# Rebalancing the FFN gate/up phase: input rounding moved from ScalarE to VectorE, and a third product chunk moved to GpSimd

A Trainium2 kernel in raw Bass, reviewed for correctness before it was run.

## The reference

~~~python
import numpy as np
import jax
import jax.numpy as jnp
def _softmax(x, axis=-1):
    return jax.nn.softmax(x, axis=axis)
def _gelu(x):
    return jax.nn.gelu(x, approximate=True)
def _silu(x):
    return jax.nn.silu(x)
def _sigmoid(x):
    return jax.nn.sigmoid(x)
def _layernorm(x, axis=-1, eps=1e-05):
    m = jnp.mean(x, axis=axis, keepdims=True)
    v = jnp.var(x, axis=axis, keepdims=True)
    return (x - m) / jnp.sqrt(v + eps)
def _scatter_add(tgt, idx, src, axis=0):
    return tgt.at[idx].add(src)
def _segment_sum(src, seg, n):
    return jax.ops.segment_sum(src, seg, n)
kernel_name = 'mk_xattn_ffn_d1_seqx_r4_8b2873'
def setup_inputs(seed: int=0):
    np.random.seed(seed)
    _w = jnp.asarray
    def _rec_inputs():
        import jax
        import jax.numpy as jnp
        _rk = jax.random.key(seed)
        x = 7.22e-05 + 1 * jax.random.normal(jax.random.fold_in(_rk, 1), (32, 128, 256), jnp.float32)
        _lenS = 128 - jax.random.randint(jax.random.fold_in(_rk, 7), (32,), 0, max(1, 128 // 4) + 1, jnp.int32)
        _lenS2 = 128 - jax.random.randint(jax.random.fold_in(_rk, 8), (32,), 0, max(1, 128 // 4) + 1, jnp.int32)
        _ctx_768P = jax.random.normal(jax.random.fold_in(_rk, 11), (32, 16, 192), jnp.float32)
        _ctx_768c = jax.random.dirichlet(jax.random.fold_in(_rk, 511), 0.3 * jnp.ones((16,), jnp.float32), (32, 128))
        _ctx_768t = jnp.einsum('bsk,bkd->bsd', _ctx_768c, _ctx_768P)
        _ctx_768t = _ctx_768t * jax.lax.rsqrt(jnp.mean(jnp.square(_ctx_768t)) + 1e-12) * 0.953939
        ctx_768 = -0.000191848 + 0.999787 * (_ctx_768t + 0.3 * jax.random.normal(jax.random.fold_in(_rk, 611), (32, 128, 192), jnp.float32))
        return (x, ctx_768)
    x, ctx_768 = _rec_inputs()
    def _L0_xattn_setup():
        import jax, jax.numpy as jnp
        import numpy as np
        NUM_HEADS = 16
        CLAMP = 10000.0
        key = jax.random.key(seed)
        ks = jax.random.split(key, 8)
        B, Nq, Nkv, Cq, Ckv = (4, 512, 512, 256, 192)
        s_q = 1.0 / np.sqrt(Cq)
        s_kv = 1.0 / np.sqrt(Ckv)
        return {'query': jax.random.normal(ks[0], (B, Nq, Cq), jnp.float32), 'key_value': jax.random.normal(ks[1], (B, Nkv, Ckv), jnp.float32), 'Wq': jax.random.normal(ks[2], (Cq, Cq), jnp.float32) * s_q, 'bq': jnp.zeros((Cq,), jnp.float32), 'Wk': jax.random.normal(ks[3], (Ckv, Cq), jnp.float32) * s_kv, 'bk': jnp.zeros((Cq,), jnp.float32), 'Wv': jax.random.normal(ks[4], (Ckv, Cq), jnp.float32) * s_kv, 'bv': jnp.zeros((Cq,), jnp.float32), 'Wo': jax.random.normal(ks[5], (Cq, Cq), jnp.float32) * s_q, 'bo': jnp.zeros((Cq,), jnp.float32)}
    _L0_xattn_all = _L0_xattn_setup()
    _L0_xattn_in = {k: v for k, v in _L0_xattn_all.items() if k in ('Wq', 'bq', 'Wk', 'bk', 'Wv', 'bv', 'Wo', 'bo')}
    del _L0_xattn_all
    def _L0_ffn_setup():
        import jax, jax.numpy as jnp
        import numpy as np
        QMAX = 127.0
        def _ste_round(v):
            return v + jax.lax.stop_gradient(jnp.round(v) - v)
        def _act_fake_quant(x, clip_factor):
            scale = jax.nn.sigmoid(clip_factor) * jnp.max(jnp.abs(x)) / QMAX
            return jnp.clip(_ste_round(x / scale), -QMAX - 1.0, QMAX) * scale
        def _weight_fake_quant(w):
            scale = jnp.max(jnp.abs(w), axis=1, keepdims=True) / QMAX
            return jnp.clip(_ste_round(w / scale), -QMAX - 1.0, QMAX) * scale
        key = jax.random.key(seed)
        k1, k2, k3, k4 = jax.random.split(key, 4)
        B, S, H, I = (8, 2048, 256, 704)
        return {'x': jax.random.normal(k1, (B, S, H), dtype=jnp.float32), 'clip_x': jnp.full((1,), 4.0, dtype=jnp.float32), 'clip_down': jnp.full((1,), 4.0, dtype=jnp.float32), 'w_gate': jax.random.normal(k2, (I, H), dtype=jnp.float32) * 0.02, 'w_up': jax.random.normal(k3, (I, H), dtype=jnp.float32) * 0.02, 'w_down': jax.random.normal(k4, (H, I), dtype=jnp.float32) * 0.02}
    _L0_ffn_all = _L0_ffn_setup()
    _L0_ffn_in = {k: v for k, v in _L0_ffn_all.items() if k in ('clip_x', 'clip_down', 'w_gate', 'w_up', 'w_down')}
    del _L0_ffn_all
    return {'x': x, 'ctx_768': ctx_768, 'L0_xattn_Wq': _L0_xattn_in['Wq'], 'L0_xattn_bq': _L0_xattn_in['bq'], 'L0_xattn_Wk': _L0_xattn_in['Wk'], 'L0_xattn_bk': _L0_xattn_in['bk'], 'L0_xattn_Wv': _L0_xattn_in['Wv'], 'L0_xattn_bv': _L0_xattn_in['bv'], 'L0_xattn_Wo': _L0_xattn_in['Wo'], 'L0_xattn_bo': _L0_xattn_in['bo'], 'L0_ffn_clip_x': _L0_ffn_in['clip_x'], 'L0_ffn_clip_down': _L0_ffn_in['clip_down'], 'L0_ffn_w_gate': _L0_ffn_in['w_gate'], 'L0_ffn_w_up': _L0_ffn_in['w_up'], 'L0_ffn_w_down': _L0_ffn_in['w_down']}
def reference(x, ctx_768, L0_xattn_Wq, L0_xattn_bq, L0_xattn_Wk, L0_xattn_bk, L0_xattn_Wv, L0_xattn_bv, L0_xattn_Wo, L0_xattn_bo, L0_ffn_clip_x, L0_ffn_clip_down, L0_ffn_w_gate, L0_ffn_w_up, L0_ffn_w_down):
    import jax
    import jax.numpy as jnp
    def _L0_xattn_ref(query, key_value, Wq, bq, Wk, bk, Wv, bv, Wo, bo):
        import jax, jax.numpy as jnp
        import numpy as np
        NUM_HEADS = 16
        CLAMP = 10000.0
        B, Nq, Cq = query.shape
        Nkv = key_value.shape[1]
        H = NUM_HEADS
        D = Cq // H
        scale = D ** (-0.5)
        q = (query @ Wq + bq).reshape(B, Nq, H, D).transpose(0, 2, 1, 3)
        k = (key_value @ Wk + bk).reshape(B, Nkv, H, D).transpose(0, 2, 1, 3)
        v = (key_value @ Wv + bv).reshape(B, Nkv, H, D).transpose(0, 2, 1, 3)
        attn = jnp.einsum('bhqd,bhkd->bhqk', q, k) * scale
        attn = jnp.clip(attn, -CLAMP, CLAMP)
        attn = jax.nn.softmax(attn, axis=-1)
        attn = jnp.where(jnp.any(jnp.isnan(attn)), jnp.asarray(1.0 / Nkv, attn.dtype), attn)
        x = jnp.einsum('bhqk,bhkd->bqhd', attn, v).reshape(B, Nq, Cq)
        return x @ Wo + bo
    def _L0_ffn_ref(x, clip_x, clip_down, w_gate, w_up, w_down):
        import jax, jax.numpy as jnp
        import numpy as np
        QMAX = 127.0
        def _ste_round(v):
            return v + jax.lax.stop_gradient(jnp.round(v) - v)
        def _act_fake_quant(x, clip_factor):
            scale = jax.nn.sigmoid(clip_factor) * jnp.max(jnp.abs(x)) / QMAX
            return jnp.clip(_ste_round(x / scale), -QMAX - 1.0, QMAX) * scale
        def _weight_fake_quant(w):
            scale = jnp.max(jnp.abs(w), axis=1, keepdims=True) / QMAX
            return jnp.clip(_ste_round(w / scale), -QMAX - 1.0, QMAX) * scale
        xq = _act_fake_quant(x, clip_x[0])
        gate = jnp.einsum('bsh,ih->bsi', xq, _weight_fake_quant(w_gate))
        up = jnp.einsum('bsh,ih->bsi', xq, _weight_fake_quant(w_up))
        h = _act_fake_quant(jax.nn.silu(gate) * up, clip_down[0])
        return jnp.einsum('bsi,hi->bsh', h, _weight_fake_quant(w_down))
    x = x + _L0_xattn_ref(_layernorm(x, axis=-1), ctx_768, L0_xattn_Wq, L0_xattn_bq, L0_xattn_Wk, L0_xattn_bk, L0_xattn_Wv, L0_xattn_bv, L0_xattn_Wo, L0_xattn_bo)
    x = x + _L0_ffn_ref(_layernorm(x, axis=-1), L0_ffn_clip_x, L0_ffn_clip_down, L0_ffn_w_gate, L0_ffn_w_up, L0_ffn_w_down)
    return x
_drawn_inputs = setup_inputs
def setup_inputs(seed=0):
    import zlib
    import numpy as np
    out = dict(_drawn_inputs(seed))
    spreads = {'L0_xattn_bq': (0.0, 0.394),
     'L0_xattn_bk': (0.0, 0.8),
     'L0_xattn_bv': (0.0, 0.1),
     'L0_xattn_bo': (0.0, 0.1)}
    factors = {}
    for name, (base, spread) in spreads.items():
        noise = np.random.default_rng([zlib.crc32(name.encode()), seed]).standard_normal(out[name].shape)
        drawn = base * np.exp(spread * noise) if base else spread * noise
        out[name] = jnp.asarray(drawn.astype(out[name].dtype))
    for name, factor in factors.items():
        out[name] = (out[name] * factor).astype(out[name].dtype)
    return out
~~~

## The kernel before

This version passed the check below.

Parts that the change does not touch are left out, as marked.

~~~python
from contextlib import ExitStack
import concourse.bass as bass
from concourse import mybir
F32 = mybir.dt.float32
BF16 = mybir.dt.bfloat16
ALU = mybir.AluOpType
ACT = mybir.ActivationFunctionType
AX = mybir.AxisListType
P = 128
B, S, C = 32, 128, 256
CK = 192
CK2 = CK - P
H, D = 16, 16
I = 704
M6 = 6
LASTM = I - 5 * P
KC = C // P
CLAMP = 10000.0
QMAX = 127.0
EPS = 1e-5
ROUND = 12582912.0
G = 4
GT = G * P
NG = B // G
FIRST, LAST = 3, 28
class Ix:
# ... lines 27 to 37 left out
    def count(self, per=1, more=1):
        k = per * self.c + more
        return k if self.i is None else self.i * (2 * per) + k
    def pair_count(self, per, more=0):
        k = per * (self.c // 2) + more
        return k if self.i is None else self.i * per + k
    def of(self, ap, width=1):
        if self.i is None:
            return ap[:, self.c * width:(self.c + 1) * width]
# ... lines 47 to 69 left out
def xattn_ffn(nc, x, ctxT, Wq, Wk, Wv, Wo, vectors, w_gate, w_up, w_down, consts, out):
    with ExitStack() as stack:
        def sb(name, shape, dt=F32):
            return stack.enter_context(nc.sbuf_tensor(name, shape, dt))
        def pb(name, shape, dt=F32):
            return stack.enter_context(nc.psum_tensor(name, shape, dt))
        def sem(name):
            return stack.enter_context(nc.semaphore(name))
        X = sb("X", [P, B, C])
# ... lines 79 to 90 left out
        Z = sb("Z", [P, B, C])
        ZMAX = sb("ZMAX", [P, B])
        down_diag = sb("down_diag", [P, KC, P])
        wgT = sb("wgT", [P, KC, M6 * P], BF16)
        wuT = sb("wuT", [P, KC, M6 * P], BF16)
        wdT = sb("wdT", [P, M6, C], BF16)
        wscale = sb("wscale", [P, 3, M6])
        winv = sb("winv", [P, 3, M6])
        small = sb("small", [P, 16])
        round_sb = sb("round_sb", [P, 1])
        eps_sb = sb("eps_sb", [P, 1])
        minus_round = sb("minus_round", [P, 1])
        wdrow = sb("wdrow", [P, C])
        gate_scale = sb("gate_scale", [P, M6])
        up_scale = sb("up_scale", [P, M6])
        hs = sb("hs", [P, M6])
        HMAX = sb("HMAX", [P, NG, 5])
        HMAX5 = sb("HMAX5", [P, NG // 2])
        ps_s = pb("ps_s", [P, 2, 512])
        ps_t = [pb(f"ps_t{k}", [P, 512]) for k in range(2)]
        ps_o = pb("ps_o", [P, 512])
        ps_m = [pb(f"ps_m{k}", [P, 512]) for k in range(3)]
        s = {n: sem(n) for n in (
            "consts_in vectors_in wk_in wq_in wv_in wo_in ctx0_in ctx1_in x0_in x1_in ffnw_in out0_done out1_done "
            "pe_s pe_t pe_pv pe_k pe_xt pe_v pe_ot pe_q pe_at pe_wo "
            "dve_init dve_max dve_m dve_sub dve_min dve_rc dve_attn dve_x1 dve_st1 dve_st2 dve_mv1 dve_mv2 "
            "dve_zmax dve_small dve_w dve_wscale dve_wq dve_part dve_scales dve_xc dve_h dve_hs dve_hmax dve_h2 dve_h5 "
            "dve_hq dve_y "
            "act_exp act_o act_kt act_xt act_v act_at act_q act_misc act_wT act_xr act_xqT act_silu act_silu5 "
            "act_up act_h1 "
            "pool_init pool_wover pool_km pool_eps1 pool_rs1 pool_xc pool_xh pool_bo pool_eps2 pool_rs2 pool_zc pool_z "
            "pool_h pool_y "
            "pe_small pe_wT pe_xqT pe_gate pe_up pe_y").split()}
        with ExitStack() as phase_a:
            def sba(name, shape, dt=F32):
                return phase_a.enter_context(nc.sbuf_tensor(name, shape, dt))
            ctx = [sba(f"ctx{k}", [P, 2, S]) for k in range(2)]
            wq = sba("wq", [P, KC, C])
            wk = sba("wk", [P, 2, C])
            wv = sba("wv", [P, 2, C])
            wo = sba("wo", [P, KC, C])
# ... lines 132 to 151 left out
            attn = sba("attn", [P, H, D])
            attnT = sba("attnT", [P, KC, P])
            wg_f = sba("wg_f", [P, M6, C])
            wu_f = sba("wu_f", [P, M6, C])
            wd_f = sba("wd_f", [P, KC, M6 * P])
            wg_q = sba("wg_q", [P, M6, C], BF16)
            wu_q = sba("wu_q", [P, M6, C], BF16)
            wd_q = sba("wd_q", [P, KC, M6 * P], BF16)
        Hb = sb("Hb", [P, NG, 5, GT])
        Hb5 = sb("Hb5", [P, NG // 2, GT])
        xs = [sb(f"xs{k}", [P, G, C]) for k in range(2)]
        xqT = [sb(f"xqT{k}", [P, KC, GT], BF16) for k in range(2)]
        upc = [sb(f"upc{k}", [P, GT]) for k in range(2)]
        hq = [sb(f"hq{k}", [P, 5, GT], BF16) for k in range(2)]
        hq5 = sb("hq5", [P, GT], BF16)
        y = [[sb(f"y{k}{h}", [P, 2, C]) for h in range(2)] for k in range(2)]
        PIECES = [[("K", 1, "act_kt"), ("Q", 1, "act_q")],
                  [("XT", 1, "act_xt"), ("V", 0, "act_v"), ("AT", -2, "act_at")],
                  [("OT", -2, "dve_attn"), ("WO", -2, "dve_x1")]]
        block = stack.enter_context(nc.Block())
        def ffn_loads(eng):
            for w_dram, w_sb in ((w_gate, wg_f), (w_up, wu_f)):
                eng.dma_start(w_sb[:, 0:5, :], w_dram[0:5 * P, :].rearrange("(m p) c -> p m c", p=P)) \
                   .then_inc(s["ffnw_in"], 16)
                for half in (0, LASTM):
                    eng.dma_start(w_sb[half:half + LASTM, 5, :], w_dram[5 * P:I, :]) \
                       .then_inc(s["ffnw_in"], 16)
            wd = w_down.rearrange("(k p) i -> p k i", p=P)
            eng.dma_start(wd_f[:, :, 0:I], wd).then_inc(s["ffnw_in"], 16)
            eng.dma_start(wd_f[:, :, I:I + LASTM], wd[:, :, 5 * P:I]).then_inc(s["ffnw_in"], 16)
        def half_of(g, ap):
            if g.i is None:
                return ap[:, g.c // 2:g.c // 2 + 1]
            return ap[:, bass.ds(g.i + g.c // 2, 1)]
        WEIGHT_CHUNKS = [[(kind, m) for m in ms] for kind in range(3) for ms in ((0, 1, 2, 3), (4, 5))]
        WEIGHT_PARTS = ((0, 1, 2, 3), (4, 5))
        GP_CHUNKS = (1, 3)
        def spread_max(eng, earlier):
            eng.wait_ge(s["dve_part"], earlier + 1)
            eng.transpose(ps_o[0:1, 256:256 + P], small[:, 0:1], ident[:, :]).then_inc(s["pe_small"], 1)
            eng.wait_ge(s["dve_part"], earlier + 2)
            eng.matmul(ps_o[:, 384:385], ones[0:1, :], small[0:1, 1:2],
                       start=True, stop=True).then_inc(s["pe_small"], 1)
        NINIT = 7
        @block.sync
        def _(eng):
            def load_x(b):
                wait(eng, s[f"x{b.par}_in"], (b - 2).pair_count(16, 16))
                eng.dma_start(b.of(X), b.rows(x).rearrange("o t c -> t o c")).then_inc(s[f"x{b.par}_in"], 16)
            def load_ctx(b):
                wait(eng, s["pe_v"], (b - 2).count())
# ... lines 203 to 221 left out
            for par in range(2):
                eng.wait_ge(s[f"out{par}_done"], 32 * (NG // 2))
        @block.tensor
        def _(eng):
# ... lines 226 to 229 left out
            def bank_free(b, chain, at):
                step = b
                while True:
# ... lines 233 to 238 left out
                    if step.i is not None or idx.there():
                        wait(eng, s[chain[at][2]], idx.count())
                        return
            def project(b, kind, bank):
                if kind == "K":
                    eng.wait_ge(s[f"ctx{b.par}_in"], b.pair_count(32, 32))
                    for c in range(KC):
                        eng.matmul(bank[:, c * P:(c + 1) * P], wk[:, 0, c * P:(c + 1) * P],
# ... lines 247 to 261 left out
                if kind == "Q":
                    if b.i is None and b.c == 0:
                        eng.wait_ge(s["wq_in"], 16)
                    wait(eng, s["act_xt"], b.count())
                    for c in range(KC):
                        for k in range(KC):
# ... lines 268 to 270 left out
                if kind == "OT":
                    wait(eng, s["act_o"], b.count())
                    for w in range(4):
                        mm = eng.transpose(bank[:, w * P:(w + 1) * P], oT[:, w, :], ident[:, :])
# ... lines 275 to 281 left out
                if kind == "WO":
                    if b.i is None and b.c == 0:
                        eng.wait_ge(s["wo_in"], 16)
                    wait(eng, s["act_at"], b.count())
                    for k in range(KC):
                        mm = eng.matmul(bank[:, 0:C], attnT[:, k, :], wo[:, k, :],
# ... lines 288 to 295 left out
            def scores(b, c):
                if not b.there():
                    return
                if c == 0:
                    wait(eng, s["pool_km"], b.count())
                    wait(eng, s["act_q"], b.count())
                wait(eng, s["dve_sub"], b.count(2, c))
                for half in range(2):
# ... lines 304 to 307 left out
            def turn(b, c, half):
                if not b.there():
                    return
                wait(eng, s["dve_sub"], b.count(2, 1 + c))
                wait(eng, s["act_exp"], b.count(4, 2 * c + half - 1))
                for j in range(4):
                    mm = eng.transpose(ps_t[half][:, j * P:(j + 1) * P], sp[c][:, half, j * P:(j + 1) * P],
                                       ident[:, :])
                mm.then_inc(s["pe_t"], 1)
            def weigh(b, c, half):
                if not b.there():
                    return
                if c == 0 and half == 0:
                    wait(eng, s["act_v"], b.count())
                    wait(eng, s["act_o"], (b - 1).count())
                wait(eng, s["dve_min"], b.count(4, 2 * c + half + 1))
                w = 2 * c + half
# ... lines 325 to 328 left out
            def turn_weights(part):
                if part == 0:
                    eng.wait_ge(s["act_exp"], 4 * B)
                    eng.wait_ge(s["dve_wq"], 3)
                    eng.wait_ge(s["dve_wscale"], 4)
                for n in WEIGHT_PARTS[part]:
                    bank = ps_t[n % 2][:, :].bitcast(BF16)
                    if n >= 2:
                        eng.wait_ge(s["act_wT"], n - 1)
                    for at, (kind, m) in enumerate(WEIGHT_CHUNKS[n]):
                        for k in range(KC):
# ... lines 340 to 343 left out
                if part == 0:
                    eng.wait_ge(s["act_o"], B)
                    for k in range(KC):
                        mm = eng.matmul(ps_o[:, k * P:(k + 1) * P], ones[:, :], down_diag[:, k, :],
# ... lines 348 to 375 left out
            spread_max(eng, 0)
            def turn_x(g, k):
                if not g.there():
                    return
                if k == 0:
                    wait(eng, s["dve_xc"], g.count())
                wait(eng, s["act_xqT"], (g - 1).count(2, k + 1))
                for t in range(G):
                    mm = eng.transpose((ps_o, ps_m[2])[k][:, t * P:(t + 1) * P],
                                       xs[g.par][:, t, k * P:(k + 1) * P], ident[:, :])
                mm.then_inc(s["pe_xqT"], 1)
            def gate_up(g, m):
                cols = slice(m * P, m * P + (P if m < 5 else LASTM))
                if m < 5:
                    bank = (g.par + m) % 2
                    gate, up = ps_s[:, bank, :], ps_m[bank][:, :]
                    wait(eng, s["act_silu"], g.count(5, m - 1))
                else:
                    rows = slice(LASTM * g.par, LASTM * g.par + LASTM)
                    gate, up = ps_t[0][rows, :], ps_t[1][rows, :]
                    wait(eng, s["act_silu5"], g.pair_count(1))
                for k in range(KC):
                    mm = eng.matmul(gate, wgT[:, k, cols], xqT[g.par][:, k, :], start=(k == 0), stop=(k == KC - 1))
                mm.then_inc(s["pe_gate"], 1)
                if m < 5:
                    g0, before = (g - 1 if m < 2 else g), (m - 2) % 5
                    if before in GP_CHUNKS:
                        wait(eng, s["act_up"], g0.count(2, before // 2 + 1))
                    else:
                        wait(eng, s["dve_h"], g0.count(3, before // 2 + 1))
                else:
                    wait(eng, s["dve_hs"], g.pair_count(1))
                for k in range(KC):
                    mm = eng.matmul(up, wuT[:, k, cols], xqT[g.par][:, k, :], start=(k == 0), stop=(k == KC - 1))
                mm.then_inc(s["pe_up"], 1)
            eng.wait_ge(s["act_wT"], len(WEIGHT_CHUNKS))
            for k in range(KC):
                turn_x(Ix(0, None, NG), k)
            def group_up(g):
                wait(eng, s["act_xqT"], g.count(2, 2))
                for m in range(M6):
                    gate_up(g, m)
                    if m in (1, 3):
                        turn_x(g + 1, m // 2)
            group_steps(eng, group_up)
            spread_max(eng, 2)
            def group_down(g):
                wait(eng, s["dve_hq"], g.count())
                rows = slice(LASTM * g.par, LASTM * g.par + LASTM)
                for half in range(2):
                    wait(eng, s["dve_y"], (g - 2).count(2, half + 1))
                    bank = ps_m[half] if g.par else ps_s[:, half, :]
                    for t in range(2):
                        tok = slice((2 * half + t) * P, (2 * half + t + 1) * P)
                        to = bank[:, t * C:(t + 1) * C]
                        for m in range(5):
                            eng.matmul(to, hq[g.par][:, m, tok], wdT[:, m, :], start=(m == 0), stop=False)
# ... lines 433 to 436 left out
        def _(eng):
# ... lines 438 to 445 left out
            eng.wait_ge(s["pool_init"], NINIT)
            eng.activation(clip_exp[:, :], clip_sb[:, :], ACT.Exp, scale=-1.0).then_inc(s["act_misc"], 1)
            def exps(b, c, half):
                if not b.there():
                    return
                wait(eng, s["pe_t"], b.count(4, 2 * c + half + 1))
                wait(eng, s["pe_pv"], (b - 1).count(4, 2 * c + half + 1))
                eng.activation(pT[c][half][:, :], ps_t[half][:, :], ACT.Exp).then_inc(s["act_exp"], 1)
            def copy_out(b, wanted, before, dst, src, done):
                if b.there():
                    wait(eng, s[wanted], b.count())
                    wait(eng, *before)
                    eng.copy(dst, src).then_inc(s[done], 1)
            def step(b):
                n = b + 1
# ... lines 461 to 472 left out
                if n.there():
                    wait(eng, s["pe_q"], n.count())
                    wait(eng, s["pe_s"], (n - 2).count(2, 2))
                    for k in range(KC):
                        act = eng.activation(qT[n.par][:, k, :], ps_m[0][:, k * P:(k + 1) * P], ACT.Identity,
                                             bias=bq_sb[:, k:k + 1])
                    act.then_inc(s["act_q"], 1)
                exps(b, 0, 1)
                m = b - 1
                if m.there():
                    wait(eng, s["pe_pv"], m.count(4, 4))
                    wait(eng, s["pe_ot"], (m - 1).count())
                    eng.copy(oT[:, :, :].rearrange("p w t -> p (w t)"), ps_o[:, :]).then_inc(s["act_o"], 1)
            def copy_weights(part):
                for n in WEIGHT_PARTS[part]:
                    eng.wait_ge(s["pe_wT"], n + 1)
                    kind, m = WEIGHT_CHUNKS[n][0]
                    chunks = len(WEIGHT_CHUNKS[n])
                    src = ps_t[n % 2][:, :].bitcast(BF16)[:, 0:chunks * C]
                    if kind == 2:
                        dst, src = wdT[:, m:m + chunks, :], src.rearrange("p (m c) -> p m c", m=chunks)
                        eng.copy(dst, src).then_inc(s["act_wT"], 1)
                    else:
                        dst = (wgT, wuT)[kind][:, :, m * P:(m + chunks) * P]
                        eng.copy(dst.rearrange("p k (m i) -> p k m i", m=chunks),
                                 src.rearrange("p (m k i) -> p k m i", m=chunks, k=KC)).then_inc(s["act_wT"], 1)
            def steps(b):
                step(b)
                if b.i is None and b.c > B:
                    copy_weights(b.c - B - 1)
            batch_steps(eng, steps)
            def round_x(g, half):
                if g.there():
                    wait(eng, s["pe_xqT"], (g - 2).count(2, 2))
                    eng.activation(xs[g.par][:, 2 * half:2 * half + 2, :], g.of(Z, G)[:, 2 * half:2 * half + 2, :],
                                   ACT.Identity, scale=small[:, 3:4], bias=round_sb[:, 0:1]) \
                       .then_inc(s["act_xr"], 1)
            def copy_xT(g, k):
                if g.there():
                    wait(eng, s["pe_xqT"], g.count(2, k + 1))
                    wait(eng, s["pe_up"], (g - 1).count(M6, 0))
                    eng.activation(xqT[g.par][:, k, :], (ps_o, ps_m[2])[k][:, :], ACT.Identity,
                                   bias=minus_round[:, 0:1]).then_inc(s["act_xqT"], 1)
            eng.activation(small[:, 8:9], round_sb[:, 0:1], ACT.Silu)
            eng.wait_ge(s["dve_scales"], 1)
            for g in range(2):
                for half in range(2):
                    round_x(Ix(g, None, NG), half)
            for k in range(KC):
                copy_xT(Ix(0, None, NG), k)
            def group_silu(g):
                for m in range(5):
                    bank = (g.par + m) % 2
                    wait(eng, s["pe_gate"], g.count(M6, m + 1))
                    hv = g.of(Hb)[:, :, m, :].rearrange("p o t -> p (o t)")
                    eng.activation(hv, ps_s[:, bank, :], ACT.Silu, scale=gate_scale[:, m:m + 1]) \
                       .then_inc(s["act_silu"], 1)
                    if m in GP_CHUNKS:
                        wait(eng, s["pe_up"], g.count(M6, m + 1))
                        wait(eng, s["pool_h"], (g - 1).count(2, m // 2 + 1))
                        eng.copy(upc[m // 2][:, :], ps_m[bank][:, :]).then_inc(s["act_up"], 1)
                    if m in (2, 4):
                        copy_xT(g + 1, m // 2 - 1)
                    if m in (0, 4):
                        round_x(g + 2, m // 4)
                if g.par:
                    wait(eng, s["pe_gate"], g.count(M6, M6))
                    h5 = half_of(g, Hb5).rearrange("p o t -> p (o t)")
                    eng.activation(h5, ps_t[0][:, :], ACT.Silu, scale=gate_scale[:, 5:6]) \
                       .then_inc(s["act_silu5"], 1)
            eng.wait_ge(s["dve_scales"], 2)
            group_steps(eng, group_silu)
            eng.wait_ge(s["dve_scales"], 3)
            def group_round(g):
                first = g.i is None and g.c == 0
                for m in range(2 if first else 5):
                    hv = g.of(Hb)[:, :, m, :]
                    act = eng.activation(hv, hv, ACT.Identity, scale=hs[:, m:m + 1], bias=round_sb[:, 0:1])
                if g.par == 0 and not first:
                    h5 = half_of(g, Hb5)
                    act = eng.activation(h5, h5, ACT.Identity, scale=hs[:, 5:6], bias=round_sb[:, 0:1])
                act.then_inc(s["act_h1"], 1)
            group_steps(eng, group_round)
        @block.gpsimd
        def _(eng):
            fills = [(ones[:, :], 1.0), (vaug[0][:, :, :], 1.0), (vaug[1][:, :, :], 1.0),
                     (minus_half[:, :], -0.5), (round_sb[:, :], ROUND), (minus_round[:, :], -ROUND),
                     (eps_sb[:, :], EPS)]
            for dst, value in fills:
# ... lines 562 to 565 left out
            def wide(column):
                return column.rearrange("p (o c) -> p o c", o=1).broadcast_to([P, 1, C])
            def step(b):
                if (b + 1).there():
                    wait(eng, s["act_kt"], (b + 1).count())
                    wait(eng, s["pe_s"], (b - 1).count(2, 2))
                    mask = headmask[:, :].rearrange("p (j o) -> p j o", o=1).broadcast_to([P, 4, KC * S])
                    keys = kT[:, :, :].rearrange("p (o k) t -> p o (k t)", o=1).broadcast_to([P, 4, KC * S])
                    eng.tensor_tensor(km[(b + 1).par][:, :, :, :].rearrange("p j k t -> p j (k t)"),
                                      keys, mask, ALU.mult).then_inc(s["pool_km"], 1)
                n, m = b + 2, b - 3
                if n.there():
# ... lines 578 to 599 left out
                if n.there():
                    wait(eng, s["pool_rs1"], n.count())
                    wait(eng, s["pool_xc"], n.count())
                    eng.tensor_tensor(xh[:, :], xh[:, :], rstd1[:, 0:1].broadcast_to([P, C]), ALU.mult) \
                       .then_inc(s["pool_xh"], 1)
                if m.there():
                    eng.tensor_tensor(m.of(Z), m.of(Z), wide(rstd2[:, 0:1]), ALU.mult).then_inc(s["pool_z"], 1)
                if n.there():
                    eng.tensor_tensor(n.of(X), n.of(X), bo_sb[:, :, :], ALU.add).then_inc(s["pool_bo"], 1)
            def steps(b):
                step(b)
                if b.i is None and 0 <= b.c < 3:
                    w = (wg_f, wu_f, wd_f)[b.c]
                    rows, cols = w.shape[1], w.shape[2]
                    eng.wait_ge(s["dve_wscale"], b.c + 1)
                    inv = winv[:, b.c, 0:rows].rearrange("p (r o) -> p r o", o=1).broadcast_to([P, rows, cols])
                    eng.tensor_tensor(w[:, :, :], w[:, :, :], inv, ALU.mult).then_inc(s["pool_wover"], 1)
            batch_steps(eng, steps)
            def group_product(g):
                for m in GP_CHUNKS:
                    wait(eng, s["act_silu"], g.count(5, m + 1))
                    wait(eng, s["act_up"], g.count(2, m // 2 + 1))
                    hv = g.of(Hb)[:, :, m, :]
                    eng.tensor_tensor(hv, hv, upc[m // 2][:, :].rearrange("p (o t) -> p o t", o=1), ALU.mult) \
                       .then_inc(s["pool_h"], 1)
            group_steps(eng, group_product)
            def group_residual(g):
                for half in range(2):
                    wait(eng, s["dve_y"], g.count(2, half + 1))
                    yb = y[g.par][half][:, :, :]
                    xb = g.of(X, G)[:, 2 * half:2 * half + 2, :]
                    eng.tensor_tensor(yb, yb, xb, ALU.add).then_inc(s["pool_y"], 1)
            group_steps(eng, group_residual)
        @block.vector
        def _(eng):
            eng.wait_ge(s["consts_in"], 16)
# ... lines 636 to 666 left out
            def weight_scale(n, w):
                sc, inv = wscale[:, n, 0:w.shape[1]], winv[:, n, 0:w.shape[1]]
                weight_step(eng.tensor_reduce(sc, w, AX.X, ALU.max, apply_absolute_value=True))
                weight_step(eng.tensor_scalar(sc, sc, 1.0 / QMAX, None, ALU.mult))
                eng.reciprocal(inv, sc).then_inc(s["dve_wscale"], 1)
            def upper_clamp(b, c, half):
                if b.there():
                    wait(eng, s["act_exp"], b.count(4, 2 * c + half + 1))
                    eng.tensor_scalar(pT[c][half][:, :], pT[c][half][:, :], 1.0, 0.0, ALU.min, ALU.max) \
                       .then_inc(s["dve_min"], 1)
            def step(b):
# ... lines 678 to 696 left out
                if m.there():
                    wait(eng, s["dve_rc"], m.count())
                    wait(eng, s["pe_at"], (m - 1).count())
                    inv = rc[:, :].rearrange("p (h o) -> p h o", o=1).broadcast_to([P, H, D])
                    eng.tensor_tensor(attn[:, :, :], sums[:, :, 0:D], inv, ALU.mult).then_inc(s["dve_attn"], 1)
                upper_clamp(b - 1, 1, 1)
                if b.i is None and 0 <= b.c < 3:
# ... lines 704 to 719 left out
                if (b + 3).there():
                    wait(eng, s[f"x{(b + 3).par}_in"], (b + 3).pair_count(16, 16))
                    wait(eng, s["dve_mv1"], (b + 2).count())
                if (b - 3).there():
                    wait(eng, s["pool_z"], (b - 3).count())
                    eng.tensor_reduce((b - 3).of(ZMAX), (b - 3).of(Z), AX.X, ALU.max,
                                      apply_absolute_value=True).then_inc(s["dve_zmax"], 1)
                if m.there():
                    eng.bn_stats(stats2[:, :].rearrange("p (o c) -> p o c", o=1), m.of(X)).then_inc(s["dve_st2"], 1)
                if (b + 3).there():
                    eng.bn_stats(stats1[:, :].rearrange("p (o c) -> p o c", o=1), (b + 3).of(X)).then_inc(s["dve_st1"], 1)
            def whole_weights(n):
                eng.wait_ge(s["pool_wover"], n + 1)
                src, dst = ((wg_f, wg_q), (wu_f, wu_q), (wd_f, wd_q))[n]
                eng.tensor_scalar(dst[:, :, :], src[:, :, :], ROUND, ROUND, ALU.add, ALU.subtract) \
                   .then_inc(s["dve_wq"], 1)
            def steps(b):
                step(b)
                if b.i is None and b.c in (1, 2):
                    whole_weights(b.c - 1)
                if b.i is None and b.c == LAST + 1:
                    whole_weights(2)
                    for k in range(KC):
                        diag = eng.tensor_scalar(down_diag[:, k, :], ident[:, :], wscale[:, 2, k:k + 1],
                                                 None, ALU.mult)
                    diag.then_inc(s["dve_wscale"], 1)
                if b.i is None and b.c == B + 1:
                    eng.wait_ge(s["act_misc"], 1)
                    eng.wait_ge(s["pe_small"], 1)
                    eng.tensor_copy(wdrow[:, :], ps_o[:, 0:C])
                    small_step(eng.tensor_scalar(clip_exp[:, :], clip_exp[:, :], 1.0, None, ALU.add))
                    small_step(eng.reciprocal(sigq[:, :], clip_exp[:, :]))
                    small_step(eng.tensor_scalar(sigq[:, :], sigq[:, :], 1.0 / QMAX, None, ALU.mult))
            batch_steps(eng, steps)
            eng.wait_ge(s["dve_zmax"], B)
            eng.tensor_reduce(small[:, 0:1], ZMAX[:, :], AX.X, ALU.max).then_inc(s["dve_part"], 1)
            eng.wait_ge(s["pe_small"], 2)
            eng.tensor_reduce(small[0:1, 1:2], ps_o[0:1, 256:256 + P], AX.X, ALU.max).then_inc(s["dve_part"], 1)
            eng.wait_ge(s["pe_small"], 3)
            small_step(eng.tensor_scalar(small[:, 2:3], ps_o[:, 384:385], sigq[:, 0:1], None, ALU.mult))
            eng.reciprocal(small[:, 3:4], small[:, 2:3]).then_inc(s["dve_scales"], 1)
            small_step(eng.tensor_scalar(gate_scale[:, :], wscale[:, 0, :], small[:, 2:3], None, ALU.mult))
            eng.tensor_scalar(up_scale[:, :], wscale[:, 1, :], small[:, 2:3], None, ALU.mult) \
               .then_inc(s["dve_scales"], 1)
            def clip_x(g):
                if g.there():
                    wait(eng, s["act_xr"], g.count(2, 2))
                    eng.tensor_scalar(xs[g.par][:, :, :], xs[g.par][:, :, :], ROUND + QMAX, ROUND - QMAX - 1,
                                      ALU.min, ALU.max).then_inc(s["dve_xc"], 1)
            clip_x(Ix(0, None, NG))
            clip_x(Ix(1, None, NG))
            def one(ap):
                return ap.rearrange("p (o t) -> p o t", o=1)
            def largest(g, m):
                if g.there():
                    if m in GP_CHUNKS:
                        wait(eng, s["pool_h"], g.count(2, m // 2 + 1))
                    else:
                        wait(eng, s["dve_h"], g.count(3, m // 2 + 1))
                    eng.tensor_reduce(g.of(HMAX)[:, :, m], g.of(Hb)[:, :, m, :], AX.X, ALU.max,
                                      apply_absolute_value=True).then_inc(s["dve_hmax"], 1)
            def product(g, m):
                wait(eng, s["act_silu"], g.count(5, m + 1))
                wait(eng, s["pe_up"], g.count(M6, m + 1))
                hv = g.of(Hb)[:, :, m, :]
                eng.tensor_tensor(hv, one(ps_m[(g.par + m) % 2][:, :]), hv, ALU.mult).then_inc(s["dve_h"], 1)
            def group_product(g):
                product(g, 0)
                largest(g - 1, 3)
                largest(g - 1, 4)
                if g.par == 0 and (g - 1).there():
                    shared_largest(g - 1)
                product(g, 2)
                largest(g, 0)
                largest(g, 1)
                product(g, 4)
                largest(g, 2)
                clip_x(g + 2)
                if g.par:
                    wait(eng, s["act_silu5"], g.pair_count(1, 1))
                    wait(eng, s["pe_up"], g.count(M6, M6))
                    h5 = half_of(g, Hb5)
                    eng.tensor_tensor(h5, one(ps_t[1][:, :]), h5, ALU.mult).then_inc(s["dve_hs"], 1)
            def shared_largest(g):
                wait(eng, s["dve_hs"], g.pair_count(1, 1))
                eng.tensor_reduce(half_of(g, HMAX5), half_of(g, Hb5), AX.X, ALU.max, apply_absolute_value=True) \
                   .then_inc(s["dve_hmax"], 1)
            group_steps(eng, group_product)
            for m in (3, 4):
                largest(Ix(NG - 1, None, NG), m)
            shared_largest(Ix(NG - 1, None, NG))
            eng.wait_ge(s["dve_hmax"], 5 * NG + NG // 2)
            small_step(eng.tensor_reduce(hs[:, 0:5], HMAX[:, :, :].rearrange("p g m -> p m g"), AX.X, ALU.max))
            small_step(eng.tensor_reduce(hs[:, 5:6], HMAX5[:, :], AX.X, ALU.max))
            small_step(eng.tensor_tensor(hs[:, :], hs[:, :], up_scale[:, :], ALU.mult))
            eng.tensor_reduce(small[:, 0:1], hs[:, :], AX.X, ALU.max).then_inc(s["dve_part"], 1)
            eng.wait_ge(s["pe_small"], 4)
            eng.tensor_reduce(small[0:1, 1:2], ps_o[0:1, 256:256 + P], AX.X, ALU.max).then_inc(s["dve_part"], 1)
            eng.wait_ge(s["pe_small"], 5)
            small_step(eng.tensor_scalar(small[:, 4:5], ps_o[:, 384:385], sigq[:, 1:2], None, ALU.mult))
            small_step(eng.reciprocal(small[:, 5:6], small[:, 4:5]))
            eng.tensor_scalar(hs[:, :], up_scale[:, :], small[:, 5:6], None, ALU.mult).then_inc(s["dve_scales"], 1)
            small_step(eng.tensor_scalar(wdrow[:, :], wdrow[:, :], small[:, 4:5], None, ALU.mult))
            def round_h(g):
                if not g.there():
                    return
                if g.i is None and g.c == 0:
                    for v, m in [(Hb[:, 0, m, :], m) for m in range(2, 5)] + [(Hb5[:, 0, :], 5)]:
                        small_step(eng.tensor_scalar(v, v, hs[:, m:m + 1], ROUND, ALU.mult, ALU.add))
                wait(eng, s["act_h1"], g.count())
                wait(eng, s["pe_y"], (g - 2).count(2, 2))
                hv, rows = hq[g.par][:, :, :], slice(LASTM * g.par, LASTM * g.par + LASTM)
                h5 = hq5[rows, :]
                eng.tensor_scalar(one(h5), half_of(g, Hb5[rows]), ROUND, QMAX,
                                  ALU.subtract, ALU.min).then_inc(s["dve_h5"], 1)
                eng.tensor_scalar(hv, g.of(Hb).rearrange("p o m t -> p (o m) t"), ROUND, QMAX,
                                  ALU.subtract, ALU.min).then_inc(s["dve_h2"], 1)
                wait(eng, s["dve_h5"], g.count())
                eng.tensor_scalar(h5, h5, -QMAX - 1, None, ALU.max)
                wait(eng, s["dve_h2"], g.count())
                eng.tensor_scalar(hv, hv, -QMAX - 1, None, ALU.max).then_inc(s["dve_hq"], 1)
            def scale_y(g, half):
                row = one(wdrow[:, :]).broadcast_to([P, 2, C])
                bank = ps_m[half][:, :] if g.par else ps_s[:, half, :]
                wait(eng, s["pe_y"], g.count(2, half + 1))
                wait(eng, s[f"out{g.par}_done"], g.pair_count(32, 0))
                eng.tensor_tensor(y[g.par][half][:, :, :], bank.rearrange("p (b c) -> p b c", b=2), row, ALU.mult) \
                   .then_inc(s["dve_y"], 1)
            eng.wait_ge(s["dve_scales"], 3)
            round_h(Ix(0, None, NG))
            def group_scale(g):
# ... lines 851 to 854 left out
def kernel(x, ctx_768, L0_xattn_Wq, L0_xattn_bq, L0_xattn_Wk, L0_xattn_bk, L0_xattn_Wv, L0_xattn_bv,
# ... lines 856 to 883 left out
    aps = [nc.dram_tensor(f"in_{n}", a.shape, mybir.dt.from_np(a.dtype), kind="ExternalInput").ap()
           for n, a in arrays.items()]
    aps.append(nc.dram_tensor("out", (B, S, C), F32, kind="ExternalOutput").ap())
# ... lines 887 to 890 left out
~~~

## The change

The FFN's first pass is rebalanced across engines. Rounding the normalised input to the int8 grid leaves ScalarE and becomes one VectorE `tensor_scalar` (multiply, then add ROUND) per group, signalled through a new `dve_xr`. In exchange, the silu×up product of chunk 4 moves from VectorE to GpSimd, fed by a ScalarE copy of the up bank into a third `upc` buffer. The helpers `gp_count` and `dve_count` derive the `act_up`, `pool_h` and `dve_h` counts from the `GP_CHUNKS` and `DVE_CHUNKS` tuples.

~~~diff
--- before.py
+++ after.py
@@ -113,11 +113,11 @@
         s = {n: sem(n) for n in (
             "consts_in vectors_in wk_in wq_in wv_in wo_in ctx0_in ctx1_in x0_in x1_in ffnw_in out0_done out1_done "
             "pe_s pe_t pe_pv pe_k pe_xt pe_v pe_ot pe_q pe_at pe_wo "
             "dve_init dve_max dve_m dve_sub dve_min dve_rc dve_attn dve_x1 dve_st1 dve_st2 dve_mv1 dve_mv2 "
-            "dve_zmax dve_small dve_w dve_wscale dve_wq dve_part dve_scales dve_xc dve_h dve_hs dve_hmax dve_h2 dve_h5 "
+            "dve_zmax dve_small dve_w dve_wscale dve_wq dve_part dve_scales dve_xr dve_xc dve_h dve_hs dve_hmax dve_h2 dve_h5 "
             "dve_hq dve_y "
-            "act_exp act_o act_kt act_xt act_v act_at act_q act_misc act_wT act_xr act_xqT act_silu act_silu5 "
+            "act_exp act_o act_kt act_xt act_v act_at act_q act_misc act_wT act_xqT act_silu act_silu5 "
             "act_up act_h1 "
             "pool_init pool_wover pool_km pool_eps1 pool_rs1 pool_xc pool_xh pool_bo pool_eps2 pool_rs2 pool_zc pool_z "
             "pool_h pool_y "
             "pe_small pe_wT pe_xqT pe_gate pe_up pe_y").split()}
@@ -160,9 +160,9 @@
         Hb = sb("Hb", [P, NG, 5, GT])
         Hb5 = sb("Hb5", [P, NG // 2, GT])
         xs = [sb(f"xs{k}", [P, G, C]) for k in range(2)]
         xqT = [sb(f"xqT{k}", [P, KC, GT], BF16) for k in range(2)]
-        upc = [sb(f"upc{k}", [P, GT]) for k in range(2)]
+        upc = [sb(f"upc{k}", [P, GT]) for k in range(3)]
         hq = [sb(f"hq{k}", [P, 5, GT], BF16) for k in range(2)]
         hq5 = sb("hq5", [P, GT], BF16)
         y = [[sb(f"y{k}{h}", [P, 2, C]) for h in range(2)] for k in range(2)]
         PIECES = [[("K", 1, "act_kt"), ("Q", 1, "act_q")],
@@ -184,9 +184,13 @@
                 return ap[:, g.c // 2:g.c // 2 + 1]
             return ap[:, bass.ds(g.i + g.c // 2, 1)]
         WEIGHT_CHUNKS = [[(kind, m) for m in ms] for kind in range(3) for ms in ((0, 1, 2, 3), (4, 5))]
         WEIGHT_PARTS = ((0, 1, 2, 3), (4, 5))
-        GP_CHUNKS = (1, 3)
+        GP_CHUNKS, DVE_CHUNKS = (1, 3, 4), (0, 2)
+        def gp_count(g, m):
+            return g.count(len(GP_CHUNKS), GP_CHUNKS.index(m) + 1)
+        def dve_count(g, m):
+            return g.count(len(DVE_CHUNKS), DVE_CHUNKS.index(m) + 1)
         def spread_max(eng, earlier):
             eng.wait_ge(s["dve_part"], earlier + 1)
             eng.transpose(ps_o[0:1, 256:256 + P], small[:, 0:1], ident[:, :]).then_inc(s["pe_small"], 1)
             eng.wait_ge(s["dve_part"], earlier + 2)
@@ -399,11 +403,11 @@
                 mm.then_inc(s["pe_gate"], 1)
                 if m < 5:
                     g0, before = (g - 1 if m < 2 else g), (m - 2) % 5
                     if before in GP_CHUNKS:
-                        wait(eng, s["act_up"], g0.count(2, before // 2 + 1))
+                        wait(eng, s["act_up"], gp_count(g0, before))
                     else:
-                        wait(eng, s["dve_h"], g0.count(3, before // 2 + 1))
+                        wait(eng, s["dve_h"], dve_count(g0, before))
                 else:
                     wait(eng, s["dve_hs"], g.pair_count(1))
                 for k in range(KC):
                     mm = eng.matmul(up, wuT[:, k, cols], xqT[g.par][:, k, :], start=(k == 0), stop=(k == KC - 1))
@@ -415,9 +419,9 @@
                 wait(eng, s["act_xqT"], g.count(2, 2))
                 for m in range(M6):
                     gate_up(g, m)
                     if m in (1, 3):
-                        turn_x(g + 1, m // 2)
+                        turn_x(g + 1, (1, 3).index(m))
             group_steps(eng, group_up)
             spread_max(eng, 2)
             def group_down(g):
                 wait(eng, s["dve_hq"], g.count())
@@ -500,25 +504,15 @@
                 step(b)
                 if b.i is None and b.c > B:
                     copy_weights(b.c - B - 1)
             batch_steps(eng, steps)
-            def round_x(g, half):
-                if g.there():
-                    wait(eng, s["pe_xqT"], (g - 2).count(2, 2))
-                    eng.activation(xs[g.par][:, 2 * half:2 * half + 2, :], g.of(Z, G)[:, 2 * half:2 * half + 2, :],
-                                   ACT.Identity, scale=small[:, 3:4], bias=round_sb[:, 0:1]) \
-                       .then_inc(s["act_xr"], 1)
             def copy_xT(g, k):
                 if g.there():
                     wait(eng, s["pe_xqT"], g.count(2, k + 1))
                     wait(eng, s["pe_up"], (g - 1).count(M6, 0))
                     eng.activation(xqT[g.par][:, k, :], (ps_o, ps_m[2])[k][:, :], ACT.Identity,
                                    bias=minus_round[:, 0:1]).then_inc(s["act_xqT"], 1)
             eng.activation(small[:, 8:9], round_sb[:, 0:1], ACT.Silu)
-            eng.wait_ge(s["dve_scales"], 1)
-            for g in range(2):
-                for half in range(2):
-                    round_x(Ix(g, None, NG), half)
             for k in range(KC):
                 copy_xT(Ix(0, None, NG), k)
             def group_silu(g):
                 for m in range(5):
@@ -528,14 +522,12 @@
                     eng.activation(hv, ps_s[:, bank, :], ACT.Silu, scale=gate_scale[:, m:m + 1]) \
                        .then_inc(s["act_silu"], 1)
                     if m in GP_CHUNKS:
                         wait(eng, s["pe_up"], g.count(M6, m + 1))
-                        wait(eng, s["pool_h"], (g - 1).count(2, m // 2 + 1))
-                        eng.copy(upc[m // 2][:, :], ps_m[bank][:, :]).then_inc(s["act_up"], 1)
+                        wait(eng, s["pool_h"], gp_count(g - 1, m))
+                        eng.copy(upc[GP_CHUNKS.index(m)][:, :], ps_m[bank][:, :]).then_inc(s["act_up"], 1)
                     if m in (2, 4):
-                        copy_xT(g + 1, m // 2 - 1)
-                    if m in (0, 4):
-                        round_x(g + 2, m // 4)
+                        copy_xT(g + 1, (2, 4).index(m))
                 if g.par:
                     wait(eng, s["pe_gate"], g.count(M6, M6))
                     h5 = half_of(g, Hb5).rearrange("p o t -> p (o t)")
                     eng.activation(h5, ps_t[0][:, :], ACT.Silu, scale=gate_scale[:, 5:6]) \
@@ -617,11 +609,11 @@
             batch_steps(eng, steps)
             def group_product(g):
                 for m in GP_CHUNKS:
                     wait(eng, s["act_silu"], g.count(5, m + 1))
-                    wait(eng, s["act_up"], g.count(2, m // 2 + 1))
+                    wait(eng, s["act_up"], gp_count(g, m))
                     hv = g.of(Hb)[:, :, m, :]
-                    eng.tensor_tensor(hv, hv, upc[m // 2][:, :].rearrange("p (o t) -> p o t", o=1), ALU.mult) \
+                    eng.tensor_tensor(hv, hv, upc[GP_CHUNKS.index(m)][:, :].rearrange("p (o t) -> p o t", o=1), ALU.mult) \
                        .then_inc(s["pool_h"], 1)
             group_steps(eng, group_product)
             def group_residual(g):
                 for half in range(2):
@@ -760,23 +752,29 @@
             eng.reciprocal(small[:, 3:4], small[:, 2:3]).then_inc(s["dve_scales"], 1)
             small_step(eng.tensor_scalar(gate_scale[:, :], wscale[:, 0, :], small[:, 2:3], None, ALU.mult))
             eng.tensor_scalar(up_scale[:, :], wscale[:, 1, :], small[:, 2:3], None, ALU.mult) \
                .then_inc(s["dve_scales"], 1)
+            def round_x(g):
+                if g.there():
+                    wait(eng, s["pe_xqT"], (g - 2).count(2, 2))
+                    eng.tensor_scalar(xs[g.par][:, :, :], g.of(Z, G), small[:, 3:4], ROUND,
+                                      ALU.mult, ALU.add).then_inc(s["dve_xr"], 1)
             def clip_x(g):
                 if g.there():
-                    wait(eng, s["act_xr"], g.count(2, 2))
+                    wait(eng, s["dve_xr"], g.count())
                     eng.tensor_scalar(xs[g.par][:, :, :], xs[g.par][:, :, :], ROUND + QMAX, ROUND - QMAX - 1,
                                       ALU.min, ALU.max).then_inc(s["dve_xc"], 1)
-            clip_x(Ix(0, None, NG))
-            clip_x(Ix(1, None, NG))
+            for g in range(2):
+                round_x(Ix(g, None, NG))
+                clip_x(Ix(g, None, NG))
             def one(ap):
                 return ap.rearrange("p (o t) -> p o t", o=1)
             def largest(g, m):
                 if g.there():
                     if m in GP_CHUNKS:
-                        wait(eng, s["pool_h"], g.count(2, m // 2 + 1))
+                        wait(eng, s["pool_h"], gp_count(g, m))
                     else:
-                        wait(eng, s["dve_h"], g.count(3, m // 2 + 1))
+                        wait(eng, s["dve_h"], dve_count(g, m))
                     eng.tensor_reduce(g.of(HMAX)[:, :, m], g.of(Hb)[:, :, m, :], AX.X, ALU.max,
                                       apply_absolute_value=True).then_inc(s["dve_hmax"], 1)
             def product(g, m):
                 wait(eng, s["act_silu"], g.count(5, m + 1))
@@ -788,19 +786,21 @@
                 largest(g - 1, 3)
                 largest(g - 1, 4)
                 if g.par == 0 and (g - 1).there():
                     shared_largest(g - 1)
+                round_x(g + 2)
                 product(g, 2)
                 largest(g, 0)
                 largest(g, 1)
-                product(g, 4)
+                clip_x(g + 2)
                 largest(g, 2)
-                clip_x(g + 2)
                 if g.par:
-                    wait(eng, s["act_silu5"], g.pair_count(1, 1))
-                    wait(eng, s["pe_up"], g.count(M6, M6))
-                    h5 = half_of(g, Hb5)
-                    eng.tensor_tensor(h5, one(ps_t[1][:, :]), h5, ALU.mult).then_inc(s["dve_hs"], 1)
+                    shared_product(g)
+            def shared_product(g):
+                wait(eng, s["act_silu5"], g.pair_count(1, 1))
+                wait(eng, s["pe_up"], g.count(M6, M6))
+                h5 = half_of(g, Hb5)
+                eng.tensor_tensor(h5, one(ps_t[1][:, :]), h5, ALU.mult).then_inc(s["dve_hs"], 1)
             def shared_largest(g):
                 wait(eng, s["dve_hs"], g.pair_count(1, 1))
                 eng.tensor_reduce(half_of(g, HMAX5), half_of(g, Hb5), AX.X, ALU.max, apply_absolute_value=True) \
                    .then_inc(s["dve_hmax"], 1)
~~~

## The check

The check is the build for the chip, then a run in the instruction-level simulator with its race detector on. The run must end, and the outputs must be finite and agree with the reference within bounds. The ways it can end:

A. it passes
B. a data race: two accesses to the same memory (SBUF, PSUM or DRAM) that nothing orders, a PSUM bank conflict among them
C. a semaphore race: a wait that different increments can meet, or an increment or clear that is not ordered with a wait and can change what the wait sees
D. deadlock or hang: instructions wait on each other for ever, whether the build finds the cycle, the simulator stops, or the run times out
E. NaN or inf turns up in an output or on the way
F. wrong values: finite, but they differ from the reference by more than the check allows
G. a read of memory that was never written or still holds another tile's data, or an access out of bounds
H. the build refuses the kernel: no space, an operand or instruction that the hardware rules do not allow, or a check of the builder such as low-precision accumulation
I. the chip stops the program with an error

## The review, before the run

**Counts.** ScalarE raises `act_up` and GpSimd raises `pool_h` in the order 1, 3, 4, three per group. `gp_count(g, m)` gives 3g+1, 3g+2 and 3g+3, which matches. VectorE raises `dve_h` for chunks 0 and 2, and `dve_count` gives 2g+1 and 2g+2, which matches. For group −1 the largest value is 3·(−1)+3 = 0, as under the old formula. `dve_hmax` still gets five per group plus one per pair, which meets `5 * NG + NG // 2`.

**PSUM up banks.** Chunk m uses `ps_m[(g.par + m) % 2]`, and its previous user is two chunks back.
- m=0 waits for (g−1, 3) on `act_up`.
- m=1 waits for (g−1, 4), now also on `act_up` with value 3g.
- m=2 and m=4 wait for chunks 0 and 2 on `dve_h`; m=3 waits for chunk 1 on `act_up`.

The choice goes through `before in GP_CHUNKS`, so it follows the new owner. ScalarE reads chunk 4 only after `pe_up` reaches 6g+5. TensorE reaches that value only after VectorE has finished chunk 2 in the same bank, so the two readers never share the bank. The last read (group 7, bank 1) precedes `group_down` through `act_up`, `pool_h` 24, `largest(…, 4)`, `dve_part` and TensorE.

**upc.** There are three buffers, indexed by `GP_CHUNKS.index(m)`. ScalarE waits `pool_h, gp_count(g - 1, m)` before overwriting, and GpSimd waits `act_up, gp_count(g, m)` before reading.

**xs.** `round_x(g + 2)` waits `pe_xqT` ≥ 2g+2, so both transposes of the old contents are done. `clip_x` waits `dve_xr, g.count()`, with one increment per group in order (1 and 2 in the prologue, g+3 in the loop). TensorE then waits `dve_xc`. The old `act_xr` counted two per group and its visible users are gone.

**Least trusted place: VectorE reading `small[:, 3:4]`.** ScalarE used to wait on `dve_scales` ≥ 1; now VectorE reads its own reciprocal as a pointer scalar with no direct wait. The Trainium skill's VectorE page warns that a same-engine read of a fresh `[P,1]` statistic is stale without a semaphore. Here `small_step(… gate_scale …)` stands between them. Its code is not shown, but chains such as `small[:, 2:3]` into `reciprocal` need it to wait for completion. The reciprocal was issued earlier on the same in-order engine. The passing version relies on the same rule: the last `h5` max has no increment and is covered by the later `dve_hq`.

**Z and memory reused from phase A.** VectorE waited for `pool_z` of every batch before ZMAX, so Z is visible to it. `pe_small` ≥ 3 follows all phase-A TensorE work, which itself waited on ScalarE's outputs. With ScalarE's wait on `dve_scales` 1 gone, `copy_xT` of group 0 is still ordered by `dve_xc` then `pe_xqT`. `gate_scale` still has the wait for 2.

**Deadlock.** VectorE before `product(g, 2)` needs `pool_h` 3g, `pe_xqT` 2g+2 and `pe_up` 6g+3. TensorE can deliver `pe_xqT` and `pe_up` before it waits on chunk 2 at m=4, and `pool_h` 3g comes from GpSimd's work on group g−1. `clip_x(g + 2)` needs only group g work, and TensorE wants it in group g+1. ScalarE's chunk-4 copy needs `pe_up` 6g+5, which does not depend on later ScalarE work. No cycle appears.

**Chunk mapping.** `(1, 3).index(m)` and `(2, 4).index(m)` give the same k values as before.

**Space.** The third `upc` adds 2 KiB. Phase B is 125 KiB, and X, Z, the weights and small tensors come to roughly 78 KiB with a guess for hidden lines. That is near 203 KiB, against about 208 KiB usable on the Trainium skill's SBUF page. It fits, with a modest margin.

**Numerics and operand forms.** Multiply then add ROUND may round twice where the old form fused. This can flip only near-ties, and the reference also rounds its quotient first. The same pointer-plus-immediate form is used in `round_h`. Shapes agree at [P, G, C].

Chances: A 0.89, B 0.03, C 0.01, D 0.02, E 0.005, F 0.015, G 0.005, H 0.02, I 0.005.

Forecast: A

## The result

The version passed the check.

## Which parts matter

Each of these was run through the same check:

- the change without its part at lines 776 to 802 (from `wait(eng, s["pool_h"], g.count(2, m // 2 + 1))`) of the kernel before: failed with a data race ("PsumBankConflict: PSUM bank conflict (core 0): DVE READ(ps_m0) and the earlier Activation READ(ps_m0) both use PSUM bank 5, partitions 0-31, and nothing orders them: the earlier instruction is Activation instruction #377 and engine DVE is only synchronized with Activation instructions through #376. Two engines may not access one 2048-byte PSUM bank within the same 32-partition quadrant at the same time, reads included and whether or not their bytes overlap (here partitions 0-127 on Activation and 0-127 on DVE): the bank is one single-ported RAM per parti")

## Why

The change moves two jobs across engines. It holds because each owner that moved took its reads, its increments and every matching wait along with it.

**Chunk 4's up bank.** ScalarE now reads chunk 4 out of `ps_m[bank]` with `eng.copy(upc[GP_CHUNKS.index(m)][:, :], ps_m[bank][:, :])`. VectorE no longer calls `product(g, 4)`.

The run with the VectorE part left out decides this point. There `product(g, 4)` stayed on VectorE while ScalarE also copied the chunk. The simulator reported two unordered reads of `ps_m0`, one by DVE and one by Activation.

The code explains it. `product` waits for `act_silu` and `pe_up`. In `group_silu` the copy comes right after the silu that raises `act_silu`, so VectorE is ordered after the silu and not after the copy. The message's "#377" against "through #376" fits that pair.

That reduced version also kept old `pool_h` and `dve_h` counts and lacked the loop's `round_x`. What those would have done alone is not shown.

**Reuse of that bank in the full change.** Before the chunk-4 up matmul, TensorE waits `dve_count(g, 2)`, so VectorE's chunk-2 read of the same bank is over. ScalarE copies only after `pe_up` reaches 6g+5. The bank's next tenant is chunk 1 of the following group, and its matmul waits `gp_count(g0, before)` on `act_up`, which is 3g+3.

**The counts.** For chunks 1, 3 and 4, `m // 2` already gives 0, 1 and 2, so only the increments per group changed: three for `act_up` and `pool_h`, two for `dve_h`. The helpers take both numbers from the tuples.

- Suppose TensorE had kept `g0.count(2, before // 2 + 1)` for `act_up`. At group 1, chunk 3 it would wait for 3 where 4 is needed, and could overwrite a bank still being copied (not run).
- Suppose TensorE had kept factor 3 for `dve_h`. In group 1, its wait before chunk 2's up matmul would ask for 4. VectorE would have raised 3, and its next increment, `product(1, 2)`, needs the `pe_up` of that same matmul. That would be a deadlock (not run).

**`upc`.** The third buffer gives chunk 4 its own slot. ScalarE waits `gp_count(g - 1, m)` on `pool_h` before overwriting. GpSimd waits `gp_count(g, m)` on `act_up` before reading. Sharing a slot without changing those waits would let a copy land under an unfinished product (not run).

**`xs`.** `round_x(g + 2)` waits `wait(eng, s["pe_xqT"], (g - 2).count(2, 2))` on its own argument. For group g of the loop that is 2g+2, so both transposes of the old contents are done. `clip_x` then waits `dve_xr` before its in-place clamp, and TensorE waits `dve_xc`. In the prologue the two instructions stand next to each other, so this wait orders the read after the write (dropping it: not run).

**The scale.** `round_x` reads `small[:, 3:4]`, written on the same engine. The `gate_scale` step and the `up_scale` instruction stand between, and the race detector accepted the order. The body of `small_step` is left out, so the exact instruction that gives the order is inferred.

**ScalarE's dropped wait.** Without `dve_scales` ≥ 1, `copy_xT` of group 0 still follows `pe_xqT`, which follows `dve_xc`, which VectorE raises later than that increment.

The runs do not settle how near the output came to its bounds, how much SBUF was left, or whether the rebalancing is faster.

## On a chip

The Trainium skill's ScalarE page says the activation's scale and bias are applied as one fused multiply-add with a single rounding. Nothing shown says whether VectorE rounds between `ALU.mult` and `ALU.add`, so near-ties on the int8 grid may fall differently on a chip. Its SBUF page also says that GpSimd instructions that read SBUF contend with VectorE instructions that have two SBUF inputs or run in a 2-port mode, so the cost of the third GpSimd product needs a hardware measurement.

## The review in hindsight

The forecast was right. The step that decided it was the bank-by-bank trace, above all "ScalarE reads chunk 4 only after `pe_up` reaches 6g+5. TensorE reaches that value only after VectorE has finished chunk 2 in the same bank". The run with a part left out failed at that kind of place: two readers of one `ps_m` bank with nothing between them. Working out 3g+1 to 3g+3 and 2g+1 to 2g+2 against the increments closed the other main risk.

There is one small gap. The review concludes "so the two readers never share the bank" from the order of chunks 2 and 4, but does not say that removing `product(g, 4)` from VectorE is what makes the conclusion true. The left-out run shows that this removal carries the weight.

The place named as least trusted, `small[:, 3:4]`, was a sensible choice. It was closed by the wait inferred in the `small_step` that stands between, whose body is left out. The space figure rested on a guess for lines left out, and the review marked it as one.

## What to carry to other kernels

When work on a PSUM bank moves from one engine to another, check that the old owner's read is gone as well as that the new one is there: two unordered reads of one bank in the same 32-partition quadrant already fail. A wait on an engine's earlier increment does not cover the instruction that engine issues next, as the silu and the copy show. When the number of increments per trip changes, recompute every wait on that semaphore on every engine with real numbers for the first few trips.
